# A change to a kernel

A Trainium2 kernel in raw Bass. Each change is traced through the code before it is run; then its result is given, and at the end why.

## The inputs

The reference program's inputs, by name, type and shape:

~~~text
L0_attn_x: float32 [4, 2048, 256]
L0_attn_Wq_down: float32 [256, 1024]
L0_attn_Wk_down: float32 [256, 1024]
L0_attn_Wv_down: float32 [256, 1024]
L0_attn_Wq_up_c: float32 [64, 8]
L0_attn_Wq_up_e: float32 [64, 8]
L0_attn_Wk_up_c: float32 [64, 8]
L0_attn_Wk_up_e: float32 [64, 8]
L0_attn_Wv_up: float32 [64, 16]
L0_attn_Wc: float32 [256, 256]
L0_ffn_Wr: float32 [256, 8]
L0_ffn_br: float32 [8]
L0_ffn_W1: float32 [8, 256, 512]
L0_ffn_b1: float32 [8, 512]
L0_ffn_W2: float32 [8, 512, 256]
L0_ffn_b2: float32 [8, 256]
~~~

## The kernel

This version passes the check below. Parts that the changes do not touch are left out, as marked.

~~~python
from contextlib import ExitStack
import math
import concourse.bass as bass
from concourse import mybir
P = 128
B, T, C = 4, 2048, 256
H, L, DH = 16, 64, 16
DHE = DH // 2
E, F = 8, 512
EPS = 1e-5
TB = 512
TILES = TB // P
CH = T // TB
NB = B * CH
# ... lines 15 to 23 left out
TOP = 2
# ... lines 25 to 29 left out
AX = mybir.AxisListType
# ... lines 31 to 36 left out
    def __init__(self, engine, sem, base=0):
        self.engine, self.sem, self.base, self.n = engine, sem, base, 0
# ... lines 39 to 44 left out
        last = nc.vector.bn_stats(stats[:, j, :], x[:, j, :])
    steps.done(last)
    for j in range(TILES):
        last = nc.vector.bn_aggr(mv[:, j, :], stats[:, j, :])
    steps.done(last)
def pair_scale(nc, steps, mv, var, rstd, shift, tmp):
    steps.done(nc.vector.tensor_scalar(var[:, :], mv[:, :, 1], EPS, None, ALU.add))
    steps.done(nc.vector.tensor_scalar(tmp[:, :].bitcast(I32), var[:, :].bitcast(I32), 1, None,
                                       ALU.logical_shift_right))
    steps.done(nc.vector.tensor_scalar(rstd.bitcast(I32), tmp[:, :].bitcast(I32), -1.0, RSQRT_MAGIC,
                                       ALU.mult, ALU.add))
    for _ in range(3):
        steps.done(nc.vector.tensor_tensor(tmp[:, :], rstd, rstd, ALU.mult))
        steps.done(nc.vector.scalar_tensor_tensor(out=tmp[:, :], in0=tmp[:, :], scalar=-0.5, in1=var[:, :],
                                                  op0=ALU.mult, op1=ALU.mult))
        steps.done(nc.vector.scalar_tensor_tensor(out=rstd, in0=tmp[:, :], scalar=1.5, in1=rstd,
                                                  op0=ALU.add, op1=ALU.mult))
    return nc.vector.scalar_tensor_tensor(out=shift, in0=mv[:, :, 0], scalar=-1.0, in1=rstd,
                                          op0=ALU.mult, op1=ALU.mult)
# ... lines 64 to 74 left out
def project(nc, x, downs, ups, rope_cos, rope_sin, parts_dram, v_dram):
    NDOWN = 3
    with ExitStack() as ctx:
        def sb(name, shape, dt):
            return ctx.enter_context(nc.sbuf_tensor(name, shape, dt))
        def sem(name):
            return ctx.enter_context(nc.semaphore(name))
        def bank(name):
            return ctx.enter_context(nc.psum_tensor(name, [P, 512], F32))
# ... lines 84 to 145 left out
        def _(sp):
# ... lines 147 to 156 left out
            for m, halves in enumerate(ups):
                for half, w in enumerate(halves):
                    for h2 in range(2):
                        rows = slice(h2 * L, (h2 + 1) * L)
                        to = up[rows, m, half, h2, :] if m < 2 else up_v[rows, h2, :]
# ... lines 162 to 164 left out
            def store(n, u):
                for i, (t, half) in enumerate(PROJ):
# ... lines 167 to 170 left out
                    to = parts_dram[t, :, half, :, :, bass.ds(n * TB, TB)]
# ... lines 172 to 185 left out
        def _(pool):
# ... lines 187 to 194 left out
            for n in range(NB):
                u = n % 2
                for i in range(2):
                    pool.wait_ge(swap_made, 2 * n + i + 1)
                    nc.gpsimd.tensor_tensor(out=swapped[:, i, :], in0=swapped[:, i, :],
                                            in1=sin[:, n % CH * TB:(n % CH + 1) * TB],
                                            op=ALU.mult).then_inc(sine_made, 1)
# ... lines 202 to 207 left out
        def _(act):
# ... lines 209 to 234 left out
            for n in range(NB):
# ... lines 236 to 250 left out
                for j in range(2):
                    act.wait_ge(v_projected, 2 * n + j + 1)
                    for half in range(2):
                        last = nc.scalar.copy(
                            v_out[:, u, :, 2 * j + half, :, 0:DH],
                            ps_v[j][:, half * C:(half + 1) * C].rearrange("p (a h d) -> p a h d", a=HG, h=GH))
# ... lines 257 to 261 left out
        def _(dve):
# ... lines 263 to 293 left out
            for n in range(NB):
# ... lines 295 to 301 left out
                for i in range(2):
# ... lines 303 to 305 left out
                    nc.vector.tensor_tensor(out=turned[:, i, :], in0=raw[:, i, :],
                                            in1=cos[:, n % CH * TB:(n % CH + 1) * TB],
                                            op=ALU.mult).then_inc(raw_read, 1)
                if n + 1 < NB:
                    low_rows(n + 1)
                for i in range(2):
                    dve.wait_ge(raw_read, 2 * n + i + 1 + PRIMED)
                    dve.wait_ge(sine_made, 2 * n + i + 1)
                    nc.vector.tensor_tensor(out=turned[:, i, :], in0=turned[:, i, :],
                                            in1=swapped[:, i, :], op=ALU.add).then_inc(turned_made, 1)
# ... lines 316 to 320 left out
        def _(pe):
# ... lines 322 to 360 left out
            for n in range(NB):
                u = n % 2
                pe.wait_ge(xt_lo_made, CC * n + CC + PRIMED)
                for i, (m, half) in enumerate(PROJ):
                    pe.wait_ge(plain_made if i < 2 else raw_copied, 2 * n + PRIMED)
                    for a in range(CC):
                        cols = slice(half * P, (half + 1) * P)
# ... lines 368 to 374 left out
                for j in range(TILES):
                    for a in range(CC):
                        cols = slice(j * P, (j + 1) * P)
# ... lines 378 to 388 left out
SLOTS = 2
# ... lines 390 to 419 left out
def attention_plan(groups, covers):
# ... lines 421 to 434 left out
    while k < len(groups) or s < len(STEP_LIST) or at < len(maxes) or outs:
# ... lines 436 to 454 left out
        def mode_of(kind):
            if kind == "turn_out" or kind == "max" and maxes[at][0] == "turn_max":
                return "whole"
# ... lines 458 to 510 left out
def attend(nc, parts_dram, v_dram, w1, w2, minus_dram, y_dram, split_dram):
# ... lines 512 to 522 left out
    with ExitStack() as ctx:
        def sb(name, shape, dt):
            return ctx.enter_context(nc.sbuf_tensor(name, shape, dt))
        def sem(name):
            return ctx.enter_context(nc.semaphore(name))
# ... lines 528 to 584 left out
        def load_heads(eng, g, t, lo, hi, done):
            b, hg, u = g // HG, g % HG, g % BUFS
            to, pieces = ((q_st, (0, 0, 1)), (k_st, (0, 1, 0)))[t]
            for i, of in enumerate(pieces):
                for par in range(2):
                    rows = slice(par * HALF_ROWS + i * DH, par * HALF_ROWS + (i + 1) * DH)
# ... lines 591 to 601 left out
        def _(sp):
            def place_minus(w, late):
# ... lines 604 to 608 left out
                for par in range(2):
                    rows = slice(par * HALF_ROWS + STACK, par * HALF_ROWS + ROWS)
# ... lines 611 to 677 left out
        def _(act):
# ... lines 679 to 681 left out
            for par in range(2):
                rows = slice(par * HALF_ROWS + STACK, par * HALF_ROWS + ROWS)
                act.dma_start(k_st[rows, :, :, :].bitcast(F32).rearrange("p u a n -> p (u a) n"),
                              ones[:, :].unsqueeze(1).broadcast_to([PARTS, BUFS * 2, T])).then_inc(ones_placed, 16)
            act.wait_ge(loaded[0], LOADS * 16)
            load(act, 1)
            for e in PLAN:
                if e[0] == "scores":
# ... lines 690 to 697 left out
                    if len(lows) == 2 and lows[0] != lows[1]:
                        for i, lo in enumerate(lows):
                            last_exp = nc.scalar.activation(prob[:, at + i, lo:TB], bank[:, i, lo:TB], ACT.Exp,
                                                            scale=DH ** -0.5)
                    else:
                        n, lo = len(lows), lows[0]
                        last_exp = nc.scalar.activation(prob[:, at:at + n, lo:TB], bank[:, 0:n, lo:TB], ACT.Exp,
# ... lines 705 to 710 left out
        def _(dve):
# ... lines 712 to 715 left out
            def take(e, slot):
                _, _, qt, pair, kc = e
                bank = ps_m[slot]
                if kc < qt // TILES:
                    return nc.vector.tensor_reduce(maxes[:, 2 * pair:2 * pair + 2, qt, kc], bank[:, :, :], AX.X,
                                                   ALU.max)
                w = piece_width(qt, kc)
                for i in range(2):
                    last = nc.vector.tensor_tensor_reduce(junk[:, slot, i, 0:w], bank[:, i, 0:w],
                                                          causal[:, TB - w:TB], 1.0, NEG, ALU.add, ALU.max,
                                                          maxes[:, 2 * pair + i, qt, kc:kc + 1])
                return last
            for e, ring in plan_with_ring():
                slot = ring % SLOTS
                if e[0] == "max":
                    dve.wait_ge(piece_made, ring + 1)
                    take(e, slot).then_inc(piece_taken, 1)
                elif e[0] == "chain":
# ... lines 734 to 736 left out
                    nc.vector.tensor_reduce(m, maxes[:, :, lo:lo + n, :], AX.X, ALU.max,
                                            negate=True).then_inc(minus_made, 1)
                elif e[0] == "turn_max":
                    j = turn_number(e[1], e[2])
                    n = GH * (QT - EARLY if e[2] else EARLY)
                    bank = ps_m[slot]
# ... lines 743 to 750 left out
                elif e[0] == "turn_out":
                    c, made = e[1] % 2, e[1] // 2
                    src = ps_m[slot][:, 0, :].rearrange("p (j h d) -> p j h d", j=TILES, h=GH)
                    dve.wait_ge(piece_made, ring + 1)
                    nc.vector.reciprocal(rec[:, c, :, :], src[:, :, :, DH]).then_inc(rec_made, 1)
# ... lines 756 to 758 left out
                    nc.vector.tensor_tensor(out=y_sb[:, c, :, :, :], in0=src[:, :, :, 0:DH],
                                            in1=rec[:, c, :, :].unsqueeze(3).broadcast_to([P, TILES, GH, DH]),
                                            op=ALU.mult).then_inc(piece_taken, 1)
        @block.tensor
        def _(pe):
            pe.wait_ge(ident_made, 2)
            pe.wait_ge(banks_clear, 1)
            def half(par, rows):
                return slice(par * HALF_ROWS, par * HALF_ROWS + rows)
            loads_seen = rows_seen = 0
            chunks_seen = 0
            for e, ring in plan_with_ring():
                slot = ring % SLOTS
                if e[0] == "scores":
# ... lines 773 to 782 left out
                    for i, (s, h) in enumerate(GROUPS[k]):
                        w, c, kt = STEP_LIST[s]
                        lo = STEP_LOW[s]
                        mm = nc.tensor.matmul(ps_s[k % 2][:, i, lo:TB],
                                              k_st[half(h % 2, ROWS), w % BUFS, h // 2, kt * P:(kt + 1) * P],
                                              q_st[half(h % 2, ROWS), w % BUFS, h // 2, c * TB + lo:(c + 1) * TB],
# ... lines 789 to 808 left out
                else:
# ... lines 810 to 813 left out
                    if e[0] == "max":
# ... lines 815 to 822 left out
                        for i in range(2):
                            mm = nc.tensor.matmul(ps_m[slot][:, i, 0:wide],
                                                  q_st[half(i, STACK), w % BUFS, pair, qt * P:(qt + 1) * P],
                                                  k_st[half(i, STACK), w % BUFS, pair, kc * TB:kc * TB + wide],
                                                  start=True, stop=True)
                    elif e[0] == "turn_max":
                        n = GH * (QT - EARLY if e[2] else EARLY)
                        pe.wait_ge(minus_made, turn_number(e[1], e[2]) + 1)
                        mm = nc.tensor.transpose(ps_m[slot][0:n, 0, 0:P], minus[:, 0:n], ident[:, :])
                    else:
                        pe.wait_ge(out_copied, e[1] + 1)
                        for j in range(TILES):
                            mm = nc.tensor.transpose(ps_m[slot][:, 0, j * P:(j + 1) * P],
                                                     out_sb[:, e[1] % CH, j * P:(j + 1) * P], ident[:, :])
                    mm.then_inc(piece_made, 1)
SLOT_TILES = TOP * B * T // P + E
PASS_TILES = (B * T + E * (P - 1)) // P
TILE_COUNT = TOP * PASS_TILES
REGION = B * T
LIST_ROWS = TOP * E * REGION + E * P
WORDS = 4
NT = B * T // P
# ... lines 845 to 850 stand in the diff
        def sb(name, shape, dt=F32):
            return ctx.enter_context(nc.sbuf_tensor(name, shape, dt))
        def sem(name):
            return ctx.enter_context(nc.semaphore(name))
        def bank(name):
            return ctx.enter_context(nc.psum_tensor(name, [P, 512], F32))
        ident = sb("ident3", [P, P])
        wc_sb = sb("wc_sb", [P, CC, C])
        wr_sb = sb("wr_sb", [P, CC, E])
        br_sb = sb("br_sb", [E, 1])
        b1_sb, b2_sb = biases
        y_in = b1_sb[:, :, :].rearrange("p (u q) (r c) -> p u (q r) c", u=YB, c=C)
        x_late = b2_sb[:, :, :].rearrange("p (u j) c -> p u j c", u=XB - 2)
        x_own = sb("x_own", [P, 2, TILES, C])
        x_in = [x_own[:, 0, :, :], x_own[:, 1, :, :], x_late[:, 0, :, :], x_late[:, 1, :, :]]
        x1 = sb("x1", [P, 2, TILES, C])
        xn = sb("xn3", [P, 2, TILES, C])
        yt = sb("yt", [P, CC, TB])
        xt = sb("xt", [P, CC, TB])
        by_expert = sb("by_expert", [E, TB])
# ... lines 871 to 884 left out
        best = [sb(f"best{i}", [P, TILES]) for i in range(TOP)]
# ... lines 886 to 888 left out
        hot = sb("hot", [P, 2, TILES, TOP, E], BF16)
        away = sb("away", [P, TILES])
        ratio = sb("ratio", [P, TILES])
        share = sb("share", [P, TILES])
        whole = sb("whole", [P, TILES])
        place = sb("place", [P, TILES, TOP, E])
        slot = sb("slot", [P, TILES, TOP])
# ... lines 896 to 898 left out
        ps_l = bank("ps_l")
        ps_c = bank("ps_c")
# ... lines 901 to 912 left out
        gate_step = sem("gate_step")
# ... lines 914 to 917 left out
        by_expert_made = sem("by_expert_made")
        logits_turned = sem("logits_turned")
        logits_read = sem("logits_read")
        hot_made = sem("hot_made")
        counted = sem("counted")
        counts_read = sem("counts_read")
        away_made = sem("away_made")
        ratio_made = sem("ratio_made")
        entries_made = sem("entries_made")
# ... lines 927 to 942 left out
        def _(sp):
# ... lines 944 to 947 left out
            def load_chunks(k):
                chunks = slice(k // 2 * WLOADS, (k // 2 + 1) * WLOADS)
                sp.dma_start(w_sb[k % 2][:, chunks, :].bitcast(F32), split_dram[k % 2][:, chunks, :]
                             ).then_inc(experts_in, 16)
            load_y(0)
            sp.dma_start(wc_sb[:, :, :], wc.rearrange("(a p) n -> p a n", p=P)).then_inc(weights_in, 16)
            load_x(0)
            load_y(1)
            sp.dma_start(wr_sb[:, :, :], wr.rearrange("(a p) n -> p a n", p=P)).then_inc(weights_in, 16)
            sp.dma_start(br_sb[:, :], br.rearrange("(e a) -> e a", a=1)).then_inc(weights_in, 16)
            for n in range(1, YB - 1):
                load_x(n)
                load_y(n + 1)
            load_x(YB - 1)
            for n in range(NB):
                if n + YB < NB:
                    sp.wait_ge(rows_turned, units(n, False) + 2)
                    load_y(n + YB)
                sp.wait_ge(x1_made, 2 * n + 2)
# ... lines 967 to 973 stand in the diff
                             bias.rearrange("(a e) n -> a (e n)", a=1).broadcast_to([P, E * width])
                             ).then_inc(biases_in, 16)
            for u in range(2):
                sp.wait_ge(rows_stored[u], 16 * (NB // 2))
            sp.wait_ge(experts_in, 16 * NB)
        @block.gpsimd
        def _(pool):
            make_identity(nc, pool, ident, ident_made)
            nc.gpsimd.memset(ones_f[:, :], 1.0).then_inc(masks_made, 1)
            nc.gpsimd.memset(ones_b[:, :], 1.0).then_inc(masks_made, 1)
            pool.wait_ge(masks_made, 2)
            for out, src in ((above_f, ones_f), (above_b, ones_b)):
                nc.gpsimd.affine_select(out=out[:, :], in_=src[:, :], compare_op=ALU.is_ge, fill=0.0, base=-1,
                                        pattern=[[1, P]], channel_multiplier=-1).then_inc(masks_made, 1)
            def scatter(n):
                pool.wait_ge(entries_made, n + 1)
                pool.wait_ge(slots_made, n + 1)
                for i in range(TOP):
                    for j in range(n * TILES, (n + 1) * TILES):
                        pool.indirect_dma_start(
# ... lines 994 to 1002 stand in the diff
            at = 0
            def copy_turned(to):
                nonlocal at
                for a in range(CC):
                    act.wait_ge(rows_turned, at + 1)
                    nc.scalar.copy(to[:, a, :], ps_t[at % 3][:, :]).then_inc(turned_copied, 1)
                    at += 1
            def normalise(n):
                act.wait_ge(scale_made, n + 1)
                if n >= 2:
                    act.wait_ge(rows_turned, units(n - 2, True) + 2)
                for j in range(TILES):
                    last = nc.scalar.activation(xn[:, n % 2, j, :], x1[:, n % 2, j, :], ACT.Identity,
                                                scale=rstd[:, n % 2, j:j + 1], bias=shift[:, n % 2, j:j + 1])
                last.then_inc(xn_made, 1)
            act.wait_ge(pattern_made, 1)
            act.dma_start(list_dram[0:P * P * 8, :].rearrange("(p g r) w -> p g (r w)", g=8, r=P),
                          pattern[:, :, :].rearrange("p r w -> p (r w)").unsqueeze(1).broadcast_to([P, 8, P * WORDS])
                          ).then_inc(prefilled, 16)
            left = (LIST_ROWS - P * P * 8) // P
            act.dma_start(list_dram[P * P * 8:LIST_ROWS, :].rearrange("(g r) w -> g (r w)", r=P),
                          pattern[0:left, :, :].rearrange("p r w -> p (r w)")).then_inc(prefilled, 16)
            spare = pattern[:, :, :].bitcast(F32).rearrange("p r w -> p (r w)")
            act.dma_start(rows_dram[B * T:B * T + P, :], spare[:, 0:C]).then_inc(prefilled, 16)
# ... lines 1027 to 1042 stand in the diff
                    copy_turned(yt)
                if 1 <= n <= NB:
                    act.wait_ge(routed, n)
                    if n > 1:
# ... lines 1047 to 1052 stand in the diff
            tt, ts, stt = nc.vector.tensor_tensor, nc.vector.tensor_scalar, nc.vector.scalar_tensor_tensor
            reduce = nc.vector.tensor_reduce
            by_token = [P, TILES, E]
            setup = Steps(dve, set_step)
            dve.wait_ge(numbers_in, 16)
            setup.done(ts(pattern[:, :, 0], numbers[:, 0:P], 1.0, float(B * T), ALU.mult, ALU.add))
            setup.done(nc.vector.memset(pattern[:, :, 1:WORDS].bitcast(F32), 0.0))
            dve.sem_inc(pattern_made, 1)
            for e in range(E):
                last = nc.vector.memset(rank[:, e:e + 1], float(E - e))
            for i in range(TOP):
                for e in range(E):
                    last = nc.vector.memset(run[:, 0, i, e:e + 1], float((i * E + e) * REGION))
            setup.done(last)
            dve.wait_ge(lanes_counted, 1)
            for j in range(TILES):
                last = ts(lane[:, j:j + 1], ps_c[:, 0:1], float(TILES), float(j), ALU.mult, ALU.add)
            setup.done(last)
            for j in range(TILES):
                last = ts(ids[:, :].rearrange("p (n j) -> p n j", j=TILES)[:, :, j], numbers[:, 0:NB], float(TB),
                          lane[:, j:j + 1], ALU.mult, ALU.add)
            setup.done(last)
            for i in range(TOP):
                last = nc.vector.tensor_copy(entry[:, :, i, 0], ids[:, :])
# ... lines 1077 to 1082 left out
            def next_gate(instruction):
                instruction.then_inc(gate_step, 1)
                gate.n += 1
            def after_norm():
                dve.wait_ge(norm_step, norm.n)
            def after_gate():
                dve.wait_ge(gate_step, gate.n)
            def newton_square(u):
                after_norm()
                next_norm(tt(tmp[:, :], rstd[:, u, :], rstd[:, u, :], ALU.mult))
            def newton_scale():
                after_norm()
                next_norm(stt(out=tmp[:, :], in0=tmp[:, :], scalar=-0.5, in1=var[:, :], op0=ALU.mult, op1=ALU.mult))
            def newton_update(u):
                after_norm()
                next_norm(stt(out=rstd[:, u, :], in0=tmp[:, :], scalar=1.5, in1=rstd[:, u, :], op0=ALU.add, op1=ALU.mult))
            def gate_best(i, values):
                after_gate()
                next_gate(reduce(best[i][:, :], values, AX.X, ALU.max))
            def gate_equal(i, values):
                after_gate()
                next_gate(tt(out=score[:, :, :], in0=values, in1=best[i][:, :].unsqueeze(2).broadcast_to(by_token),
                             op=ALU.is_equal))
            def gate_rank():
                after_gate()
                next_gate(tt(out=score[:, :, :], in0=score[:, :, :],
                             in1=rank[:, :].unsqueeze(1).broadcast_to(by_token), op=ALU.mult))
            def gate_top():
                after_gate()
                next_gate(reduce(top[:, :], score[:, :, :], AX.X, ALU.max))
            def gate_hot(m, i):
# ... lines 1114 to 1122 stand in the diff
                        dve.wait_ge(rows_stored[n % 2], 16 * (n // 2))
                        dve.wait_ge(xn_made, n - 1)
                    for i in range(2):
                        dve.wait_ge(mixed, 2 * n + i + 1)
# ... lines 1127 to 1241 stand in the diff
            at = 0
            def turn(rows):
                nonlocal at
                for a in range(CC):
                    if at >= 3:
                        pe.wait_ge(turned_copied, at - 2)
                    for j in range(TILES):
                        last = nc.tensor.transpose(ps_t[at % 3][:, j * P:(j + 1) * P], rows[:, j, a * P:(a + 1) * P],
                                                   ident[:, :])
                    last.then_inc(rows_turned, 1)
                    at += 1
            def turn_y(n):
                pe.wait_ge(y_loaded[n % YB], 16 * (n // YB + 1))
                turn(y_in[:, n % YB, :, :])
            def mix_heads(n):
                pe.wait_ge(turned_copied, units(n, False) + 2)
                for j in range(TILES):
                    if j % 2 == 0 and n >= 1:
                        pe.wait_ge(x1_made, 2 * (n - 1) + j // 2 + 1)
                    for a in range(CC):
                        last = nc.tensor.matmul(ps_x[j // 2][:, (j % 2) * C:(j % 2 + 1) * C],
                                                yt[:, a, j * P:(j + 1) * P], wc_sb[:, a, :],
                                                start=(j % 2 == 0 and a == 0), stop=(a == CC - 1),
                                                skip_group_check=True)
                    if j % 2:
                        last.then_inc(mixed, 1)
            def route(n):
                pe.wait_ge(turned_copied, units(n, True) + 2)
                if n >= 1:
                    pe.wait_ge(by_expert_made, n)
                for a in range(CC):
                    last = nc.tensor.matmul(ps_r[0:E, :], wr_sb[:, a, :], xt[:, a, :], start=(a == 0),
                                            stop=(a == CC - 1))
# ... lines 1275 to 1284 stand in the diff
                pe.wait_ge(hot_made, n + 1)
                if n >= 1:
                    pe.wait_ge(counts_read, n)
                    pe.wait_ge(slots_made, n)
                here = hot[:, n % 2, :, :, :].rearrange("p j i e -> p j (i e)")
                for j in range(TILES):
                    nc.tensor.matmul(ps_c[:, j * TOP * E:(j + 1) * TOP * E], above_b[:, :], here[:, j, :],
                                     start=(j == 0), stop=False, skip_group_check=True)
                for j in range(TILES):
                    for to in range(j + 1, TILES + 1):
                        last = nc.tensor.matmul(ps_c[:, to * TOP * E:(to + 1) * TOP * E], ones_b[:, :], here[:, j, :],
                                                start=False, stop=True, skip_group_check=True)
                last.then_inc(counted, 1)
            pe.wait_ge(masks_made, 4)
            nc.tensor.matmul(ps_c[:, 0:1], above_f[:, :], ones_f[:, 0:1], start=True, stop=True
                             ).then_inc(lanes_counted, 1)
            turn_y(0)
# ... lines 1302 to 1320 stand in the diff
    steps = Steps(dve, step)
    nc.vector.memset(clipped[:, TILE_COUNT:TILE_COUNT + 3], 0.0)
    for i in range(TOP):
        at = i * PASS_TILES
        nc.vector.tensor_copy(clipped[:, at:at + E], numbers[:, 0:E])
        for e in range(E):
            last = ts(own[:, i, e:e + 1], counts[:, i, e:e + 1], float(-(i * E + e) * REGION - 1), 0.0, ALU.add,
                      ALU.max)
    steps.done(last)
    steps.done(nc.vector.tensor_copy(whole_i[:, :, :], own[:, :, :]))
    steps.done(ts(whole_i[:, :, :], whole_i[:, :, :], P.bit_length() - 1, None, ALU.logical_shift_right))
    steps.done(nc.vector.tensor_copy(tiles[:, :, :], whole_i[:, :, :]))
    end, at, d = tiles, 0, 1
    while d < E:
        new = ends[at]
        nc.vector.tensor_copy(new[:, :, 0:d], end[:, :, 0:d])
        steps.done(tt(out=new[:, :, d:E], in0=end[:, :, d:E], in1=end[:, :, 0:E - d], op=ALU.add))
        end, at, d = new, 1 - at, 2 * d
    table = [P, MORE, E]
    number = numbers[:, 0:MORE]
    for i in range(TOP):
        here = slice(i * PASS_TILES + E, (i + 1) * PASS_TILES)
        steps.done(tt(out=passed[:, :, :], in0=number.unsqueeze(2).broadcast_to(table),
                      in1=end[:, i, :].unsqueeze(1).broadcast_to(table), op=ALU.is_ge))
        steps.done(nc.vector.tensor_reduce(expert[:, :], passed[:, :, :], AX.X, ALU.add))
        steps.done(tt(out=passed[:, :, :], in0=passed[:, :, :],
                      in1=tiles[:, i, :].unsqueeze(1).broadcast_to(table), op=ALU.mult))
        steps.done(nc.vector.tensor_reduce(skipped[:, :], passed[:, :, :], AX.X, ALU.add))
        ts(clipped[:, here], expert[:, :], float(E - 1), None, ALU.min)
        ts(beyond[:, :], expert[:, :], float(E), float((TOP - 1 - i) * E * REGION), ALU.is_ge, ALU.mult)
        steps.done(tt(out=skipped[:, :], in0=number, in1=skipped[:, :], op=ALU.subtract))
        steps.done(stt(out=skipped[:, :], in0=skipped[:, :], scalar=float(P), in1=beyond[:, :],
                       op0=ALU.mult, op1=ALU.add))
        steps.done(stt(out=skipped[:, :], in0=expert[:, :], scalar=float(REGION), in1=skipped[:, :],
                       op0=ALU.mult, op1=ALU.add))
        steps.done(ts(row_of[:, here], skipped[:, :], float(i * E * REGION + P), None, ALU.add))
    nxt = [clipped[:, i:i + TILE_COUNT] for i in range(4)]
    steps.done(stt(out=word[:, :], in0=nxt[3], scalar=float(E), in1=nxt[2], op0=ALU.mult, op1=ALU.add))
    steps.done(stt(out=word[:, :], in0=word[:, :], scalar=float(E), in1=nxt[1], op0=ALU.mult, op1=ALU.add))
    steps.done(stt(out=expert_of[:, :], in0=word[:, :], scalar=float(E), in1=nxt[0], op0=ALU.mult, op1=ALU.add))
# ... lines 1361 to 1370 left out
def experts(nc, block, slots_made, listed_rows, w_sb, numbers, counts, entry, slots, biases, biases_in, rows_dram, pairs_dram, list_dram, out):
    w_hi, w_lo = w_sb
    FO = F // P
    with ExitStack() as ctx:
        def sb(name, shape, dt=F32):
            return ctx.enter_context(nc.sbuf_tensor(name, shape, dt))
        def sem(name):
            return ctx.enter_context(nc.semaphore(name))
        def banks(name):
            return [ctx.enter_context(nc.psum_tensor(f"{name}{i}", [P, 512], F32)) for i in range(2)]
# ... lines 1381 to 1394 left out
        space = (sb("own", [P, TOP, E]), sb("whole_i", [P, TOP, E], I32), sb("tiles", [P, TOP, E]),
                 [sb(f"ends{i}", [P, TOP, E]) for i in range(2)], sb("passed", [P, MORE, E]),
# ... lines 1397 to 1421 left out
        def _(sp):
# ... lines 1423 to 1431 left out
            sp.wait_ge(slots_made, NB)
            sp.wait_ge(listed_rows, 16 * NT * TOP)
# ... lines 1434 to 1438 left out
        def _(pool):
# ... lines 1440 to 1449 left out
            def gather_first_half(s):
# ... lines 1451 to 1456 left out
                nc.gpsimd.tensor_scalar(late[:, k:k + 1], lists[:, s % LISTS, 0:1], 2.0, 1.0, ALU.mult, ALU.add
# ... lines 1458 to 1465 left out
            def scatter(s):
                pool.wait_ge(z_made, s + 1)
                to, lo = (pairs_dram, 0) if s < PASS_TILES else (out_v, C)
                pool.indirect_dma_start(to[:, :], bass.IndirectOffsetOnAxis(ap=lists[:, s % LISTS, 0:1], axis=0),
                                        rows[:, s % ROWBUFS, lo:2 * C], None, bounds_check=B * T - 1,
                                        oob_is_err=False).then_inc(scattered[s % ROWBUFS], 16)
            pool.wait_ge(slots_made, NB)
# ... lines 1473 to 1475 left out
            for s in range(TILE_COUNT):
                scatter(s)
# ... lines 1478 to 1490 left out
        def _(act):
# ... lines 1492 to 1505 left out
            act.wait_ge(slots_made, NB)
# ... lines 1507 to 1523 left out
        def _(dve):
# ... lines 1525 to 1528 left out
            def add_bias(s, e):
                dve.wait_ge(h_summed, s + 1)
                nc.vector.tensor_tensor(out=h[:, s % 2, :], in0=ps_h[s % 2][:, :],
                                        in1=b1_sb[:, bass.ds(e, 1), :].rearrange("p a n -> p (a n)"),
                                        op=ALU.add).then_inc(h_made, 1)
# ... lines 1534 to 1538 left out
            def add_second_bias(s, e):
# ... lines 1540 to 1542 left out
                nc.vector.tensor_tensor(out=y[:, s % YBUFS, :], in0=ps_y[s % 2][:, 0:C],
                                        in1=b2_sb[:, bass.ds(e, 1), :].rearrange("p a n -> p (a n)"),
                                        op=ALU.add).then_inc(y_made, 1)
            def add_rows(s):
# ... lines 1547 to 1551 left out
                nc.vector.scalar_tensor_tensor(out=rows[:, s % ROWBUFS, C:2 * C], in0=y[:, s % YBUFS, :],
                                               scalar=lists[:, s % LISTS, 1:2].bitcast(F32),
                                               in1=rows[:, s % ROWBUFS, lo:lo + C], op0=ALU.mult, op1=ALU.add
                                               ).then_inc(z_made, 1)
            dve.wait_ge(slots_made, NB)
# ... lines 1557 to 1584 left out
        def _(pe):
# ... lines 1586 to 1593 left out
            def first_layer(s, e):
# ... lines 1595 to 1597 left out
                for a in range(CC):
                    chunk = bass.ds(e * CC + a, 1)
                    cols = slice(a * P, (a + 1) * P)
# ... lines 1601 to 1612 left out
            def second_layer(s, e):
# ... lines 1614 to 1616 left out
                for f in range(FO):
                    chunk = bass.ds(e * 2 + HALF + f // 2, 1)
                    cols, to = slice(f * P, (f + 1) * P), slice((f % 2) * C, (f % 2 + 1) * C)
# ... lines 1620 to 1623 left out
            pe.wait_ge(slots_made, NB)
# ... lines 1625 to 1650 left out
def transformer_block(nc, w, out):
# ... lines 1652 to 1656 left out
    split_dram = [nc.dram_tensor(f"split_{half}", (P, CHUNKS, WCH), F32).ap() for half in ("hi", "lo")]
# ... lines 1658 to 1664 left out
    with ExitStack() as ctx:
        w_sb = [ctx.enter_context(nc.sbuf_tensor(f"experts_{half}", [P, CHUNKS, WCH], F32R)) for half in ("hi", "lo")]
# ... lines 1667 to 1669 left out
        slots_made = ctx.enter_context(nc.semaphore("slots_made"))
# ... lines 1671 to 1673 left out
        run = ctx.enter_context(nc.sbuf_tensor("run", [P, 2, TOP, E], F32))
        entry = ctx.enter_context(nc.sbuf_tensor("entry", [P, NT, TOP, WORDS], I32))
        slots = ctx.enter_context(nc.sbuf_tensor("slots", [P, NT, TOP], I32))
        mix(nc, w["L0_attn_x"], y_dram, w["L0_attn_Wc"], w["L0_ffn_Wr"], w["L0_ffn_br"], split_dram,
            w["tile_numbers"], w_sb, w["L0_ffn_b1"], w["L0_ffn_b2"], biases, biases_in, block, slots_made, scattered, numbers, run, entry, slots, rows_dram, pairs_dram, list_dram)
        experts(nc, block, slots_made, scattered, w_sb, numbers, run[:, NB % 2, :, :], entry, slots, biases, biases_in, rows_dram, pairs_dram,
# ... lines 1680 to 1701 left out
~~~

## The check

Each version is built for the chip and then run in the instruction-level simulator with its race detector on. The run must end, and the outputs must be finite and agree with the reference within bounds. A version can fail by a data race, a semaphore race, a deadlock, NaN or inf, wrong values, a read of memory that it has not written, or a refusal by the build. The simulator fills memory that was never written with NaN and refuses most reads of bytes that still belong to an earlier tile.

## Change 1, to the kernel above

~~~diff
--- before.py
+++ after.py
@@ -845,6 +845,9 @@
 WLOADS = 4
 YB = 4
 XB = 4
+GATE_LAG = 3
+PLACE_LAG = 4
+LATE_CHUNKS = 4
 def mix(nc, x, y_dram, wc, wr, br, split_dram, tile_numbers, w_sb, b1, b2, biases, biases_in, block, slots_made, scattered, numbers, run, entry, slots, rows_dram,
         pairs_dram, list_dram):
     with ExitStack() as ctx:
@@ -967,7 +970,10 @@
                 sp.dma_start(rows_v[n, :, :, :], x1[:, n % 2, :, :]).then_inc(rows_stored[n % 2], 16)
                 if n + XB < NB:
                     load_x(n + XB)
-                load_chunks(n)
+                if n < NB - LATE_CHUNKS:
+                    load_chunks(n)
+            for k in range(NB - LATE_CHUNKS, NB):
+                load_chunks(k)
             sp.wait_ge(rows_turned, units(NB - 1, False) + 2)
             for bias, to, width in ((b1, b1_sb, F), (b2, b2_sb, C)):
                 sp.dma_start(to[:, :, :].rearrange("p e n -> p (e n)"),
@@ -994,9 +1000,8 @@
                             list_dram[:, :], bass.IndirectOffsetOnAxis(ap=slots[:, j, i:i + 1], axis=0),
                             entry[:, j, i, :], None).then_inc(scattered, 16)
             pool.wait_ge(prefilled, 4 * 16)
-            for n in range(NB + 2):
-                if n >= 2:
-                    scatter(n - 2)
+            for n in range(NB):
+                scatter(n)
         @block.scalar
         def _(act):
             act.dma_start(numbers[:, :], tile_numbers).then_inc(numbers_in, 16)
@@ -1027,16 +1032,12 @@
             act.dma_start(pairs_dram[B * T:B * T + P, :], spare).then_inc(prefilled, 16)
             copy_turned(yt)
             act.wait_ge(weights_in, 3 * 16)
-            for n in range(NB + 2):
+            for n in range(NB + GATE_LAG):
                 if n == 0:
                     act.wait_ge(mixed, 2)
                     copy_turned(yt)
                 if 1 <= n <= NB:
                     normalise(n - 1)
-                if n >= 2:
-                    act.wait_ge(away_made, n - 1)
-                    nc.scalar.activation(ratio[:, :], away[:, :], ACT.Exp).then_inc(ratio_made, 1)
-                if 1 <= n <= NB:
                     copy_turned(xt)
                 if n + 2 < NB:
                     act.wait_ge(mixed, 2 * n + 4)
@@ -1047,6 +1048,9 @@
                         act.wait_ge(logits_turned, n - 1)
                     nc.scalar.activation(by_expert[:, :], ps_r[0:E, :], ACT.Identity,
                                          bias=br_sb[:, 0:1]).then_inc(by_expert_made, 1)
+                if n >= GATE_LAG:
+                    act.wait_ge(away_made, n - GATE_LAG + 1)
+                    nc.scalar.activation(ratio[:, :], away[:, :], ACT.Exp).then_inc(ratio_made, 1)
             act.wait_ge(prefilled, 4 * 16)
         @block.vector
         def _(dve):
@@ -1114,9 +1118,40 @@
                 after_gate()
                 return tt(out=hot[:, m % 2, :, i, :], in0=score[:, :, :],
                           in1=top[:, :].unsqueeze(2).broadcast_to(by_token), op=ALU.is_equal)
-            for n in range(NB + 2):
-                normal, m = n < NB, n - 2
-                logits = ps_l[:, 0:TILES * E].rearrange("p (j e) -> p j e", e=E)
+            def share_of(m):
+                dve.wait_ge(ratio_made, m + 1)
+                next_gate(ts(whole[:, :], ratio[:, :], 1.0, None, ALU.add))
+            def share_inverse():
+                after_gate()
+                next_gate(nc.vector.reciprocal(share[:, :], whole[:, :]))
+            def fill_entries(m):
+                after_gate()
+                tokens = slice(m * TILES, (m + 1) * TILES)
+                nc.vector.tensor_copy(entry[:, tokens, 0, 1].bitcast(F32), share[:, :])
+                tt(out=entry[:, tokens, 1, 1].bitcast(F32), in0=ratio[:, :], in1=share[:, :],
+                   op=ALU.mult).then_inc(entries_made, 1)
+            def count_on(m):
+                dve.wait_ge(counted, m + 1)
+                next_gate(tt(out=place[:, :, :, :], in0=ps_c[:, 0:TILES * TOP * E].rearrange(
+                    "p (j i e) -> p j i e", i=TOP, e=E),
+                    in1=run[:, m % 2, :, :].unsqueeze(1).broadcast_to([P, TILES, TOP, E]), op=ALU.add))
+                tt(out=run[:, 1 - m % 2, :, :], in0=ps_c[:, TILES * TOP * E:(TILES + 1) * TOP * E].rearrange(
+                    "p (i e) -> p i e", e=E), in1=run[:, m % 2, :, :], op=ALU.add).then_inc(counts_read, 1)
+            def place_own(m):
+                after_gate()
+                next_gate(tt(out=place[:, :, :, :], in0=place[:, :, :, :], in1=hot[:, m % 2, :, :, :], op=ALU.mult))
+            def place_sum():
+                after_gate()
+                next_gate(reduce(slot[:, :, :], place[:, :, :, :], AX.X, ALU.add))
+            def place_slots(m):
+                after_gate()
+                nc.vector.tensor_copy(slots[:, m * TILES:(m + 1) * TILES, :], slot[:, :, :]).then_inc(slots_made, 1)
+                dve.wait_ge(counts_read, m + 1)
+            for n in range(NB + PLACE_LAG):
+                normal, m, d = n < NB, n - GATE_LAG, n - PLACE_LAG
+                gating, placing = 0 <= m < NB, d >= 0
+                half = m % 2 * TILES * E
+                logits = ps_l[:, half:half + TILES * E].rearrange("p (j e) -> p j e", e=E)
                 if normal:
                     dve.wait_ge(x_loaded[n % XB], 16 * (n // XB + 1))
                     if n >= 2:
@@ -1127,115 +1162,99 @@
                         tt(out=x1[:, n % 2, 2 * i:2 * i + 2, :],
                            in0=ps_x[i][:, :].rearrange("p (j d) -> p j d", j=2),
                            in1=x_in[n % XB][:, 2 * i:2 * i + 2, :], op=ALU.add).then_inc(x1_made, 1)
+                if placing:
+                    share_of(d)
+                if normal:
                     for j in range(TILES):
                         if j % 2 == 0:
                             dve.wait_ge(x1_made, 2 * n + j // 2 + 1)
                         last = nc.vector.bn_stats(stats[:, j, :], x1[:, n % 2, j, :])
                     next_norm(last)
-                if m >= 0:
-                    dve.wait_ge(logits_turned, m + 1)
-                    gate_best(0, logits)
+                if placing:
+                    share_inverse()
                 if normal:
                     after_norm()
                     for j in range(TILES):
                         last = nc.vector.bn_aggr(mv[:, j, :], stats[:, j, :])
                     next_norm(last)
-                if m >= 0:
-                    gate_equal(0, logits)
+                if placing:
+                    fill_entries(d)
+                if gating:
+                    dve.wait_ge(logits_turned, m + 1)
+                    gate_best(0, logits)
                 if normal:
                     after_norm()
                     if n >= 2:
                         dve.wait_ge(xn_made, n - 1)
                     next_norm(ts(var[:, :], mv[:, :, 1], EPS, None, ALU.add))
-                if m >= 0:
-                    gate_rank()
+                if gating:
+                    gate_equal(0, logits)
                 if normal:
                     after_norm()
                     next_norm(ts(tmp[:, :].bitcast(I32), var[:, :].bitcast(I32), 1, None, ALU.logical_shift_right))
-                if m >= 0:
-                    gate_top()
+                if gating:
+                    gate_rank()
                 if normal:
                     after_norm()
                     next_norm(ts(rstd[:, n % 2, :].bitcast(I32), tmp[:, :].bitcast(I32), -1.0, RSQRT_MAGIC,
                                  ALU.mult, ALU.add))
-                if m >= 0:
-                    if m >= 2:
-                        dve.wait_ge(counted, m - 1)
+                if gating:
+                    gate_top()
+                if normal:
+                    newton_square(n % 2)
+                if gating:
                     next_gate(gate_hot(m, 0))
                 if normal:
-                    newton_square(n % 2)
-                if m >= 0:
+                    newton_scale()
+                if gating:
                     after_gate()
                     instruction = stt(out=rest[:, :, :], in0=hot[:, m % 2, :, 0, :], scalar=NEG, in1=logits,
                                       op0=ALU.mult, op1=ALU.add)
                     instruction.then_inc(logits_read, 1)
                     dve.wait_ge(logits_read, m + 1)
                 if normal:
-                    newton_scale()
-                if m >= 0:
+                    newton_update(n % 2)
+                if gating:
                     gate_best(1, rest[:, :, :])
                 if normal:
-                    newton_update(n % 2)
-                if m >= 0:
+                    newton_square(n % 2)
+                if gating:
                     gate_equal(1, rest[:, :, :])
                 if normal:
-                    newton_square(n % 2)
-                if m >= 0:
+                    newton_scale()
+                if gating:
                     tt(out=away[:, :], in0=best[1][:, :], in1=best[0][:, :], op=ALU.subtract).then_inc(away_made, 1)
                     gate_rank()
                 if normal:
-                    newton_scale()
-                if m >= 0:
+                    newton_update(n % 2)
+                if gating:
                     gate_top()
                 if normal:
-                    newton_update(n % 2)
-                if m >= 0:
+                    newton_square(n % 2)
+                if gating:
                     gate_hot(m, 1).then_inc(hot_made, 1)
                 if normal:
-                    newton_square(n % 2)
-                if m >= 0:
-                    dve.wait_ge(ratio_made, m + 1)
-                    next_gate(ts(whole[:, :], ratio[:, :], 1.0, None, ALU.add))
-                if normal:
                     newton_scale()
-                if m >= 0:
-                    after_gate()
-                    next_gate(nc.vector.reciprocal(share[:, :], whole[:, :]))
+                if placing:
+                    count_on(d)
                 if normal:
                     newton_update(n % 2)
-                if m >= 0:
-                    after_gate()
-                    tokens = slice(m * TILES, (m + 1) * TILES)
-                    nc.vector.tensor_copy(entry[:, tokens, 0, 1].bitcast(F32), share[:, :])
-                    tt(out=entry[:, tokens, 1, 1].bitcast(F32), in0=ratio[:, :], in1=share[:, :],
-                       op=ALU.mult).then_inc(entries_made, 1)
+                if placing:
+                    place_own(d)
                 if normal:
                     after_norm()
                     stt(out=shift[:, n % 2, :], in0=mv[:, :, 0], scalar=-1.0, in1=rstd[:, n % 2, :],
                         op0=ALU.mult, op1=ALU.mult).then_inc(scale_made, 1)
+                if placing:
+                    place_sum()
                 if normal:
                     dve.wait_ge(scale_made, n + 1)
                     here = slice(n * TILES, (n + 1) * TILES)
                     for word, values in ((2, rstd), (3, shift)):
                         nc.vector.tensor_copy(entry[:, here, :, word].bitcast(F32),
                                               values[:, n % 2, :].unsqueeze(2).broadcast_to([P, TILES, TOP]))
-                if m >= 0:
-                    dve.wait_ge(hot_made, m + 1)
-                    dve.wait_ge(counted, m + 1)
-                    next_gate(tt(out=place[:, :, :, :], in0=ps_c[:, 0:TILES * TOP * E].rearrange(
-                        "p (j i e) -> p j i e", i=TOP, e=E),
-                        in1=run[:, m % 2, :, :].unsqueeze(1).broadcast_to([P, TILES, TOP, E]), op=ALU.add))
-                    tt(out=run[:, 1 - m % 2, :, :], in0=ps_c[:, TILES * TOP * E:(TILES + 1) * TOP * E].rearrange(
-                        "p (i e) -> p i e", e=E), in1=run[:, m % 2, :, :], op=ALU.add).then_inc(counts_read, 1)
-                    after_gate()
-                    next_gate(tt(out=place[:, :, :, :], in0=place[:, :, :, :], in1=hot[:, m % 2, :, :, :],
-                                 op=ALU.mult))
-                    after_gate()
-                    next_gate(reduce(slot[:, :, :], place[:, :, :, :], AX.X, ALU.add))
-                    after_gate()
-                    nc.vector.tensor_copy(slots[:, m * TILES:(m + 1) * TILES, :], slot[:, :, :]
-                                          ).then_inc(slots_made, 1)
-                    dve.wait_ge(counts_read, m + 1)
+                if placing:
+                    place_slots(d)
         @block.tensor
         def _(pe):
             pe.wait_ge(ident_made, 2)
@@ -1275,10 +1294,11 @@
                 last.then_inc(routed, 1)
             def turn_logits(n):
                 pe.wait_ge(by_expert_made, n + 1)
-                if n >= 1:
-                    pe.wait_ge(logits_read, n)
+                if n >= 2:
+                    pe.wait_ge(logits_read, n - 1)
                 for j in range(TILES):
-                    last = nc.tensor.transpose(ps_l[:, j * E:(j + 1) * E], by_expert[:, j * P:(j + 1) * P],
+                    at_j = (n % 2 * TILES + j) * E
+                    last = nc.tensor.transpose(ps_l[:, at_j:at_j + E], by_expert[:, j * P:(j + 1) * P],
                                                ident[0:E, 0:E])
                 last.then_inc(logits_turned, 1)
             def count(n):
@@ -1302,19 +1322,20 @@
             pe.wait_ge(weights_in, 3 * 16)
             mix_heads(0)
             turn_y(1)
-            for n in range(NB + 2):
+            for n in range(NB + PLACE_LAG):
+                if 2 <= n < NB + 2:
+                    turn_logits(n - 2)
+                if n >= PLACE_LAG:
+                    count(n - PLACE_LAG)
                 if n + 1 < NB:
                     mix_heads(n + 1)
                 if 1 <= n <= NB:
                     pe.wait_ge(xn_made, n)
                     turn(xn[:, (n - 1) % 2, :, :])
-                if n >= 2:
-                    count(n - 2)
                 if n + 2 < NB:
                     turn_y(n + 2)
                 if 1 <= n <= NB:
                     route(n - 1)
-                    turn_logits(n - 1)
 def tiles_by_expert(nc, dve, step, numbers, counts, row_of, expert_of, space):
     own, whole_i, tiles, ends, passed, expert, skipped, beyond, clipped, word = space
     tt, ts, stt = nc.vector.tensor_tensor, nc.vector.tensor_scalar, nc.vector.scalar_tensor_tensor
~~~

### Trace

1. The hunks in order:
- Constants: GATE_LAG 3, PLACE_LAG 4, LATE_CHUNKS 4.
- SP: the last four `load_chunks` move behind the loop.
- Pool: `scatter` runs over 0..NB-1.
- ACT: `ratio` for index n-3 moves to the end of trip n.
- DVE helpers: share, entries, count and place are split out. Gating is m=n-3 and placing is d=n-4, and `logits` picks a half of `ps_l`.
- DVE body: the waits on `counted, m-1` and `hot_made, m+1` go.
- PE `turn_logits`: waits `logits_read, n-1` from n>=2 and writes columns `(n%2*TILES+j)*E`.
- PE loop: `turn_logits(n-2)` and `count(n-4)` come first in a trip.

2. SP. NB=16, so k=0..11 load inside the loop and 12..15 after it. The chunk slices k//2*4 stay 0..31, each `w_sb` half receives all eight slices, and `experts_in` reaches 16*16. No slice is loaded twice, and the final `experts_in` wait still counts all of them.

3. Pool. `scatter(n)` waits `entries_made, n+1` and `slots_made, n+1`. Both come from DVE trip n+4. Words 2 and 3 of `entry` are written at DVE trip n, ahead of that `slots_made`; the trip count NB covers all sixteen blocks.

4. Can the trips deadlock? Take trip 8.
- PE `turn_logits(6)` needs by_expert_made 7 (ACT trip 7) and logits_read 5 (m=4, DVE trip 7).
- `count(4)` needs hot_made 5 (m=4, DVE trip 7) and counts_read/slots_made 4 (d=3, DVE trip 7).
- `mix_heads(9)` needs x1_made 17 and 18, the start of DVE trip 8, which itself needs mixed 18 from PE trip 7.
- DVE `share_of(4)` needs ratio_made 5 from ACT trip 7, which needs away_made 5 from DVE trip 7.
- DVE gating m=5 needs logits_turned 6 from PE trip 7.
- DVE `count_on(4)` needs counted 5 from PE trip 8, ahead of the mix.

Every edge points backwards or to an earlier place in the same trip.

5. First and last trips. Trip 3 gates m=0 after `turn_logits(0)` in PE trip 2. Trip 4 places d=0. ACT ends at n=18 with ratio 15. DVE ends at n=19 with d=15. PE ends at n=19 with `count(15)`, and `turn_logits(15)` runs at n=17, before DVE gates m=15 at n=18. ACT writes by_expert(15) at n=16, waiting for logits_turned 15 from PE trip 16, where `turn_logits(14)` stands before `route(15)`. Counts meet.

6. `hot` lost the wait on `counted`. Does gate_hot(m,0) overwrite `hot[m%2]` while `count(m-2)` reads it? For m=5 at trip 8, trip 7 ran `count_on(3)` with `dve.wait_ge(counted, 4)`, so the PE is done with block 3. DVE `place_own(3)` finished before the gated `place_sum`. As for the removed `hot_made` wait, `counted, d+1` is reached only after PE's `pe.wait_ge(hot_made, n+1)`. Closed by these two.

7. `away` and `ratio` are single buffers. DVE writes away(5) in trip 8 after `share_of(4)` waited ratio_made 5, so ACT has finished reading away(4). ACT writes ratio(5) after away_made 6, whose instruction follows `fill_entries(4)` on the FIFO DVE queue, with completed gate steps between. Neither buffer is overtaken.

8. DVE chains: `share_inverse`, `fill_entries`, `place_own`, `place_sum` and `place_slots` each call `after_gate()`, and `gate.n` counts every interleaved `next_gate`. `run[d%2]` was written by `count_on(d-1)`, closed by `dve.wait_ge(counts_read, m + 1)` in `place_slots`. `logits_read, m+1` still follows the `rest` write. The read-after-write pairs carry semaphores.

9. ACT/PE buffers: `by_expert` for index n-1 is rewritten after logits_turned n-1, so `turn_logits(n-2)` has read the old one. `route(n-1)` waits by_expert_made n-1 before `ps_r` is rewritten. The order of `ps_t` units on PE stays y(n+2) after x(n-1), and ACT copies in the same order. `xt` and `yt` keep their protections.

10. `ps_l` is one bank, [P, 512] F32, 2 KiB. The halves are columns 0..31 and 32..63, bytes 0..127 and 128..255. Are accesses to the two halves ordered? Take k=6 in PE trip 8: it writes columns 0..31 on all 128 partitions after logits_read 5 (block 4 read) and by_expert_made 7. DVE trip 8 reads block 5, columns 32..63, in `gate_best(0, logits)`, `gate_equal(0, logits)` and the `rest` op.

11. What could order those two? DVE waits before the reads are `x_loaded` and `rows_stored` (SP's DMAs), xn_made 7 (ACT trip 7), mixed 18 (PE trip 7), logits_turned 6 (`turn_logits(5)`, PE trip 7), ratio_made 5 and its own steps. None needs `turn_logits(6)`. The PE waits only logits_read 5, while DVE's read of block 5 gives logits_read 6. ACT's by_expert(6) needs routed 7 and logits_turned 6, also no link to DVE's block 5 reads. So the transposes and the three reads float against each other.

12. Bytes are disjoint, but the Trainium skill's PSUM page says a TensorE write and a VectorE read in one bank and quadrant at once collide even at disjoint columns, and asks for semaphores by bank. All four quadrants are shared here. The old `pe.wait_ge(logits_read, n)` ordered every turn behind the previous block's last read; the new threshold is one lower. The first exposed pair is `turn_logits(1)` in PE trip 3 with DVE reads of block 0 in trip 3. It repeats in every later trip until block 15.

13. Could timing keep them apart? The PE turns at the head of its trip, while DVE first does x1, bn_stats and bn_aggr; no semaphore holds either, so a detector that works on order rather than on time would see it. A detector working on bytes alone would not.

14. Weighing: waits, counts and chains close. The riskiest access, the transpose into one half of `ps_l` against DVE reads of the other half, has no line that closes it at bank level. A bank conflict is the expected first failure. The doubt is whether the overlap is judged by bank.

Verdict before the run: it fails with a data race (chance of passing: 40 in 100).

### Result

The version failed with a data race.

~~~text
PsumBankConflict: PSUM bank conflict (core 0): PE WRITE(ps_l) and the earlier DVE READ(ps_l) both use PSUM bank 6, partitions 0-31, and nothing orders them: the earlier instruction is DVE instruction #3569 and engine PE is only synchronized with DVE instructions through #3525.
Prior Instruction I-26718 : DVE TensorScalarPtr wait:S[gate_step]>=5 out=[dt.float32@rest4_set:[[32, 128], [1, 32]]] in=[dt.bfloat16@hot_set:[[128, 128], [16, 4], [1, 8]], -300000000000000000000000000000000000000, dt.float32@ps_l_set:[[512, 128], [1, 32]]] op0=AluOpType.mult reverse0=False op1=AluOpType.add reverse1=False apply_transpose=False is_tensor_scalar_addr=False is_scalar_tensor_tensor=True is_tensor_tensor_scan=False negate_second_output=False  update:S[logits_read]++1
Current Instruction I-28108 :  PE Matmult wait:S[by_expert_made]>=2 out=[dt.float32@ps_l_set+32:[[512, 128], [1, 8]]] in=[dt.float32@ident3_set:[[128, 8], [1, 8]], dt.float32@by_expert_set:[[512, 8], [1, 128]]] start_tensor_calc=True stop_tensor_calc=True is_transpose=True tile_size=(32, 128) tile_position=(0, 0) 
~~~

## Trying a fix

Steps 10 to 12 found it. The PE Matmult writing `ps_l_set+32` after `by_expert_made>=2` is `turn_logits(1)`; DVE #3569, updating `logits_read`, reads block 0 for `rest`. They share bank 6, and the PE knows DVE only through #3525. The threshold `n - 1` is the fault.

~~~diff
--- before.py
+++ after.py
@@ -1295,6 +1295,6 @@
             def turn_logits(n):
                 pe.wait_ge(by_expert_made, n + 1)
-                if n >= 2:
-                    pe.wait_ge(logits_read, n - 1)
+                if n >= 1:
+                    pe.wait_ge(logits_read, n)
                 for j in range(TILES):
                     at_j = (n % 2 * TILES + j) * E
~~~

Each turn now follows every read of the previous block, which closes the bank in both directions because DVE still waits for `logits_turned`. The new risk is a cycle. In PE trip 8, `logits_read` 6 comes from DVE trip 8 before `count_on(4)`; its `mixed` 18, `logits_turned` 6 and `ratio_made` 5 come from trips 7. The last turn needs 15, given in trip 17. Lags and halves stay. A hidden second fault is the remaining doubt. Chance of passing: 87 in 100.

The patched version passed the check.

The pass confirms that `pe.wait_ge(logits_read, n)` from `n >= 1` closes the bank conflict and adds no deadlock; the patched version was not run on a chip. The cause names only the threshold `n - 1`, but the guard `if n >= 2` belongs to the fault too: with the threshold alone restored, `turn_logits(1)` would still have no such wait. The patch changes both. The patch cures the fault and gives up the overlap of a turn with the previous block's reads, so the two halves no longer buy one.

## Why change 1 failed

The rule is on the Trainium skill's PSUM page: a TensorE write and a VectorE read in one bank and quadrant at the same time collide even at disjoint columns, so the order has to hold per bank and quadrant. Before the change `if n >= 1: pe.wait_ge(logits_read, n)` supplied it.

On a chip the unordered pair, if it overlaps in time, raises `PSUM_COLLISION` with mostly wrong read data, by that page; not run.

The trace in hindsight. Steps 10 to 12 decided it, and they hold: they named the very pair of the message. The failing run settles the doubt of steps 13 and 14: this detector judges by bank, not by bytes alone. The patched version passed with the lags, the loop order and the handling of `ratio` as the change left them, which agrees with steps 4 and 7, though no run tested either step alone.

To carry over. When a PSUM tile is split into halves for two engines and a semaphore threshold is lowered by one to match, check the pairs by bank and quadrant: disjoint columns of one bank and quadrant still need an order between the accesses of two engines, such as a TensorE write and a VectorE read.
